# Moving the stores of the finished sparse-batch outputs from the Sync queue to the Activation queue

A Trainium2 kernel in raw Bass, reviewed for correctness before it was run.

## The reference

~~~python
import numpy as np
import jax
import jax.numpy as jnp
def _softmax(x, axis=-1):
    return jax.nn.softmax(x, axis=axis)
def _gelu(x):
    return jax.nn.gelu(x, approximate=True)
def _silu(x):
    return jax.nn.silu(x)
def _sigmoid(x):
    return jax.nn.sigmoid(x)
def _layernorm(x, axis=-1, eps=1e-05):
    m = jnp.mean(x, axis=axis, keepdims=True)
    v = jnp.var(x, axis=axis, keepdims=True)
    return (x - m) / jnp.sqrt(v + eps)
def _scatter_add(tgt, idx, src, axis=0):
    return tgt.at[idx].add(src)
def _segment_sum(src, seg, n):
    return jax.ops.segment_sum(src, seg, n)
kernel_name = 'mk_seq_postln_d1_jaxref_r4_88f30e'
def setup_inputs(seed: int=0):
    np.random.seed(seed)
    _w = jnp.asarray
    def _L0_attn_setup():
        import jax, jax.numpy as jnp
        import numpy as np
        import math
        DIM = 256
        NUM_HEADS = 16
        HEAD_DIM = DIM // NUM_HEADS
        MAX_BIAS = 8.0
        SCALE = HEAD_DIM ** (-0.5)
        def _alibi_slopes(n):
            def pow2(n):
                start = 2.0 ** (-2.0 ** (-(math.log2(n) - 3)))
                return [start * start ** i for i in range(n)]
            if math.log2(n).is_integer():
                return pow2(n)
            c = 2 ** math.floor(math.log2(n))
            return pow2(c) + _alibi_slopes(2 * c)[0::2][:n - c]
        def _rotate_half(t):
            t1, t2 = jnp.split(t, 2, axis=-1)
            return jnp.concatenate([-t2, t1], axis=-1)
        key = jax.random.key(seed)
        k1, k2, k3, k4 = jax.random.split(key, 4)
        B, N, C = (2, 512, DIM)
        x = jax.random.normal(k1, (B, N, C), dtype=jnp.float32)
        qkv_w = jax.random.normal(k2, (3 * C, C), dtype=jnp.float32) * C ** (-0.5)
        proj_w = jax.random.normal(k3, (C, C), dtype=jnp.float32) * C ** (-0.5)
        proj_b = jax.random.normal(k4, (C,), dtype=jnp.float32) * 0.01
        slopes = jnp.asarray(np.array(_alibi_slopes(NUM_HEADS), dtype=np.float32))
        return {'x': x, 'qkv_w': qkv_w, 'proj_w': proj_w, 'proj_b': proj_b, 'slopes': slopes}
    _L0_attn_in = _L0_attn_setup()
    def _L0_ffn_setup():
        import jax, jax.numpy as jnp
        import numpy as np
        E = 8
        K = 2
        key = jax.random.key(seed)
        ks = jax.random.split(key, 8)
        B, T, d = (4, 512, 256)
        h = 4 * d // E
        s = 0.02
        X = jax.random.normal(ks[0], (B, T, d), jnp.float32)
        routing_W = jax.random.normal(ks[1], (E, d), jnp.float32) * s
        expert_bias = jnp.zeros((E,), jnp.float32)
        sW1 = jax.random.normal(ks[2], (d, h), jnp.float32) * s
        sb1 = jnp.zeros((h,), jnp.float32)
        sW2 = jax.random.normal(ks[3], (h, d), jnp.float32) * s
        sb2 = jnp.zeros((d,), jnp.float32)
        rW1 = jax.random.normal(ks[4], (E, d, h), jnp.float32) * s
        rb1 = jnp.zeros((E, h), jnp.float32)
        rW2 = jax.random.normal(ks[5], (E, h, d), jnp.float32) * s
        rb2 = jnp.zeros((E, d), jnp.float32)
        return dict(X=X, routing_W=routing_W, expert_bias=expert_bias, sW1=sW1, sb1=sb1, sW2=sW2, sb2=sb2, rW1=rW1, rb1=rb1, rW2=rW2, rb2=rb2)
    _L0_ffn_in = _L0_ffn_setup()
    _d = {'L0_attn_x': _L0_attn_in['x'], 'L0_attn_qkv_w': _L0_attn_in['qkv_w'], 'L0_attn_proj_w': _L0_attn_in['proj_w'], 'L0_attn_proj_b': _L0_attn_in['proj_b'], 'L0_attn_slopes': _L0_attn_in['slopes'], 'L0_ffn_routing_W': _L0_ffn_in['routing_W'], 'L0_ffn_expert_bias': _L0_ffn_in['expert_bias'], 'L0_ffn_sW1': _L0_ffn_in['sW1'], 'L0_ffn_sb1': _L0_ffn_in['sb1'], 'L0_ffn_sW2': _L0_ffn_in['sW2'], 'L0_ffn_sb2': _L0_ffn_in['sb2'], 'L0_ffn_rW1': _L0_ffn_in['rW1'], 'L0_ffn_rb1': _L0_ffn_in['rb1'], 'L0_ffn_rW2': _L0_ffn_in['rW2'], 'L0_ffn_rb2': _L0_ffn_in['rb2']}
    _x0 = _d['L0_attn_x']
    _d['L0_attn_x'] = jax.random.normal(jax.random.fold_in(jax.random.key(seed), 1), (16, 512, 256), dtype=_x0.dtype)
    del _x0
    return _d
def reference(L0_attn_x, L0_attn_qkv_w, L0_attn_proj_w, L0_attn_proj_b, L0_attn_slopes, L0_ffn_routing_W, L0_ffn_expert_bias, L0_ffn_sW1, L0_ffn_sb1, L0_ffn_sW2, L0_ffn_sb2, L0_ffn_rW1, L0_ffn_rb1, L0_ffn_rW2, L0_ffn_rb2):
    def _L0_attn_ref(x, qkv_w, proj_w, proj_b, slopes):
        import jax, jax.numpy as jnp
        import numpy as np
        import math
        DIM = 256
        NUM_HEADS = 16
        HEAD_DIM = DIM // NUM_HEADS
        MAX_BIAS = 8.0
        SCALE = HEAD_DIM ** (-0.5)
        def _alibi_slopes(n):
            def pow2(n):
                start = 2.0 ** (-2.0 ** (-(math.log2(n) - 3)))
                return [start * start ** i for i in range(n)]
            if math.log2(n).is_integer():
                return pow2(n)
            c = 2 ** math.floor(math.log2(n))
            return pow2(c) + _alibi_slopes(2 * c)[0::2][:n - c]
        def _rotate_half(t):
            t1, t2 = jnp.split(t, 2, axis=-1)
            return jnp.concatenate([-t2, t1], axis=-1)
        B, N, C = x.shape
        H, D = (NUM_HEADS, HEAD_DIM)
        qkv = (x @ qkv_w.T).reshape(B, N, 3, H, D).transpose(2, 0, 3, 1, 4)
        q, k, v = (qkv[0], qkv[1], qkv[2])
        inv_freq = 1.0 / 10000.0 ** (jnp.arange(0, D, 2, dtype=jnp.float32) / D)
        freqs = jnp.arange(N, dtype=jnp.float32)[:, None] * inv_freq[None, :]
        sin = jnp.tile(jnp.sin(freqs), (1, 2))
        cos = jnp.tile(jnp.cos(freqs), (1, 2))
        q = q * cos + _rotate_half(q) * sin
        k = k * cos + _rotate_half(k) * sin
        attn = jnp.einsum('bhqd,bhkd->bhqk', q, k) * SCALE
        pos = jnp.arange(N, dtype=jnp.float32)
        diff = pos[None, :] - pos[:, None]
        diff = jnp.where(diff > 0, 0.0, diff)
        alibi = diff[None, :, :] * slopes[:, None, None] * MAX_BIAS
        attn = attn + alibi[None]
        w = jax.nn.softmax(attn, axis=-1)
        out = jnp.einsum('bhqk,bhkd->bhqd', w, v)
        out = out.transpose(0, 2, 1, 3).reshape(B, N, C)
        return out @ proj_w.T + proj_b
    def _L0_ffn_ref(X, routing_W, expert_bias, sW1, sb1, sW2, sb2, rW1, rb1, rW2, rb2):
        import jax, jax.numpy as jnp
        import numpy as np
        E = 8
        K = 2
        B, T, d = X.shape
        shared = jax.nn.silu(X @ sW1 + sb1) @ sW2 + sb2
        logits = jnp.einsum('btd,ed->bte', X, routing_W) + expert_bias
        activation = jnp.sqrt(jax.nn.softplus(logits))
        top_vals, top_idx = jax.lax.top_k(activation, K)
        combine = jnp.sum(jax.nn.one_hot(top_idx, E, dtype=X.dtype) * top_vals[..., None], axis=-2)
        Xf = X.reshape(-1, d)
        cf = combine.reshape(-1, E)
        hdn = jax.nn.silu(jnp.einsum('nd,edh->enh', Xf, rW1) + rb1[:, None, :])
        y = jnp.einsum('enh,ehd->end', hdn, rW2) + rb2[:, None, :]
        routed = jnp.einsum('ne,end->nd', cf, y).reshape(B, T, d)
        return shared + routed
    x = L0_attn_x
    x = _layernorm(x + _L0_attn_ref(x, L0_attn_qkv_w, L0_attn_proj_w, L0_attn_proj_b, L0_attn_slopes), axis=-1)
    x = _layernorm(x + _L0_ffn_ref(x, L0_ffn_routing_W, L0_ffn_expert_bias, L0_ffn_sW1, L0_ffn_sb1, L0_ffn_sW2, L0_ffn_sb2, L0_ffn_rW1, L0_ffn_rb1, L0_ffn_rW2, L0_ffn_rb2), axis=-1)
    return x
_drawn_inputs = setup_inputs
def setup_inputs(seed=0):
    import zlib
    import numpy as np
    out = dict(_drawn_inputs(seed))
    spreads = {'L0_ffn_expert_bias': (0.0, 0.1),
     'L0_ffn_sb1': (0.0, 0.732),
     'L0_ffn_sb2': (0.0, 0.1),
     'L0_ffn_rb1': (0.0, 0.501),
     'L0_ffn_rb2': (0.0, 0.1)}
    factors = {'L0_attn_proj_b': 4.119}
    for name, (base, spread) in spreads.items():
        noise = np.random.default_rng([zlib.crc32(name.encode()), seed]).standard_normal(out[name].shape)
        drawn = base * np.exp(spread * noise) if base else spread * noise
        out[name] = jnp.asarray(drawn.astype(out[name].dtype))
    for name, factor in factors.items():
        out[name] = (out[name] * factor).astype(out[name].dtype)
    return out
~~~

## The kernel before

This version passed the check below.

Parts that the change does not touch are left out, as marked.

~~~python
from contextlib import ExitStack
import numpy as np
import concourse.bass as bass
from concourse import mybir
ALU = mybir.AluOpType
ACT = mybir.ActivationFunctionType
F32 = mybir.dt.float32
BF16 = mybir.dt.bfloat16
F16 = mybir.dt.float16
F32R = mybir.dt.float32r
U32 = mybir.dt.uint32
AX = mybir.AxisListType.X
NB, T, C = 16, 512, 256
H, D = 16, 16
E = 8
NC = NB * 32
LAG = 14
APART = tuple(range(32))
PV = (1, 3)
EPS = 1e-5
NBOUND = 7
SWAP = [(i // 16) * 16 + (i % 16 + 8) % 16 for i in range(32)]
QK = ((-23, -22), (-18, -17), (-11, -7), (-5, -1))
SHUFFLE = (2, 2, 2, 2)
ROPE = (1, 1, 1, 3, 3)
PARTS_OUT = 5
V = ((10, 12), (15, 17))
XT_LOAD = -41
X_LOAD = 43
ASSEMBLE = -6
M_SPLIT, M_OUT, M_IN = (-1, -1, 2)
EVAC = 24
SUMS_OUT, SUMS_IN, RECIP, REC_OUT, REC_IN, SCALE = (2, 2, 5, 5, 6, 8)
PAIR = 11
BIASX = 55
PROJ = ((58, 61), (65, 65))
RESIDUAL = (61, 65)
VAR1 = 66
NORM1 = (68, 68)
TURN = (69, 71)
ROUTE = 72
LOGITS = 73
LOGITS_ADD = 73
TOP2 = (74, 75)
RANK = 77
PLACE = 77
SCATTER = (78, 79, 80, 81, 82, 83, 84, 85)
UP = (77, 78)
GATE = 83
DOWN = (87, 89)
BASE_OUT = 93
EXPS = 76
SOFTPLUS = (78, 99)
POW = 104
LAST_EXPS, LAST_SOFTPLUS, LAST_POW = (78, (80, 81), 85)
LOADB, TURNB, UPB, GATEB, DOWNB, STOREB = (-2, 0, 1, 2, 3, 4)
GROUPS = (6, 6, 2)
BLOCKS_AT = ((90, 4.0, 25, 250, 4.0), (92, 2.0, 27, 146, 3.0), (92, 1.0, 11, 103, 2.0))
FINALS_AT = ((278, 13), (158, 5), (125, 6))
DENSE = 2
DENSE_AT = ((93, 1), (86, 1))
LOADD, GATED, DOWND = (-5, 1, 2)
WEIGHTS, VAR3, NORM3, OUTD = (0, 24, 25, 27)
BASE_IN, GATHER, ADD, VAR2, NORM2, OUT = (-1, (1, 2, 2, 4), (3, 4, 5, 6), 6, 8, 8)
LATE, PREP, PADS = 11, (18, 20, 22, 24), 40
WARM = (5, 6, 4, 4, 5)
NG = 3
NX = 4
LEAD = D - 1
FIRST, LAST = -36, NC + 200
SPARSE = NB - DENSE
ROWS = 256
REGION = ROWS + 512 * max(GROUPS)
ALL_GROUPS = GROUPS + (1,) * DENSE
GROUP_OF = [g for g, n in enumerate(ALL_GROUPS) for _ in range(n)]
LAST_OF = [sum(ALL_GROUPS[:g + 1]) - 1 for g in range(len(ALL_GROUPS))]
NBLOCKS = [4 * n + E - 1 for n in GROUPS]
FIRST_BLOCK = [sum(NBLOCKS[:g]) for g in range(len(GROUPS) + 1)]
JMAX, TMAX = max(NBLOCKS), 2 * max(GROUPS)
BLOCK_OF = {32 * LAST_OF[g] + (at + int(j * per) if j < n else at2 + int((j - n) * per2)): FIRST_BLOCK[g] + j
            for g, (at, per, n, at2, per2) in enumerate(BLOCKS_AT) for j in range(NBLOCKS[g])}
FINAL_OF = {32 * LAST_OF[g] + at + int(k * per): LAST_OF[g] + 1 - GROUPS[g] + k
            for g, (at, per) in enumerate(FINALS_AT) for k in range(GROUPS[g])}
DENSE_OF = {32 * (SPARSE + k) + at + x * per: E * k + x for k, (at, per) in enumerate(DENSE_AT) for x in range(E)}
BANK = ([(("down", j), DOWN[j], DOWN[j]) for j in range(2)] + [(("qk", i), QK[i][0], QK[i][-1]) for i in range(4)]
# ... lines 86 to 89 left out
BANKB = [(("downb", 0), DOWNB), (("upb", 0), UPB), (("turnb", 0), TURNB)]
# ... lines 91 to 105 left out
LOAD_BLOCKS, LOAD_EXPERTS = loads(BLOCK_OF, LOADB, DOWNB), loads(DENSE_OF, LOADD, DOWND)
def block_due(s, at):
    return BLOCK_OF.get(s - at, -1)
def final_due(s, at):
    return FINAL_OF.get(s - at, -1)
def dense_due(s, at):
# ... lines 112 to 129 left out
def _build(nc, ctx, A, out):
    def sb(name, shape, dt=F32):
        return ctx.enter_context(nc.sbuf_tensor(name, shape, dt))
    def ps(name, shape, dt=F32):
        return ctx.enter_context(nc.psum_tensor(name, shape, dt))
    def dr(name, shape, dt):
        return nc.dram_tensor(name, shape, dt, kind="Internal").ap()
    def sem(name):
        return ctx.enter_context(nc.semaphore(name))
# ... lines 139 to 212 left out
    gg = [sb(f"gg{i}", [128, 2, C]) for i in range(3)]
    bs = [sb(f"bs{i}", [128, 4, C]) for i in range(2)]
    pS = ps("pS", [128, 2, T])
    pT = ps("pT", [128, 2, T])
# ... lines 217 to 231 left out
    raw_q, sh_q = (gg[i][:, :, :].rearrange("p k c -> p (k c)") for i in range(2))
    parts_q = bs[0][:, :, :].rearrange("p (k t) c -> p k (t c)", k=2)
    hot = ee[:, 1, 0, 0:H]
    bpos = ee[:, 0, 0:4, :].rearrange("p a t -> p (a t)")[:, 0:30 * 64].rearrange("p (r e) -> p r e", e=64)
# ... lines 236 to 248 left out
    rows_w, pad_w, base_w = sem("rows_w"), sem("pad_w"), sem("base_w")
    out_w = [sem(f"out_w{i}") for i in range(2)]
    y_w = [sem(f"y_w{i}") for i in range(3)]
    bs_in = [sem(f"bs_in{i}") for i in range(2)]
# ... lines 253 to 270 left out
    s_lg, s_u, s_sp, s_act, s_both, s_pos, s_tab, s_posy = (
        sem(n) for n in ("s_lg", "s_u", "s_sp", "s_act", "s_both", "s_pos", "s_tab", "s_posy"))
    s_th, s_hs, s_thb, s_hb, s_add, s_o = (sem(n) for n in ("s_th", "s_hs", "s_thb", "s_hb", "s_add", "s_o"))
    G = bank_uses()
    SETS = 6
    GROUP_OF_BLOCK = [g for g, n in enumerate(NBLOCKS) for _ in range(n)]
# ... lines 277 to 303 left out
    def _(e):
# ... lines 305 to 386 left out
            j = q - FIRST_BLOCK[g]
            if j == 0:
                e.wait_ge(s_tab, g + 1)
                e.wait_ge(rows_w, 16 * 8 * (LAST_OF[g] + 1))
                e.wait_ge(pad_w, 32)
            row = e.value_load(tab[0:1, g, j:j + 1], min_val=0, max_val=E * REGION - ROWS)
            wrow = e.value_load(tab[0:1, g, JMAX + j:JMAX + j + 1], min_val=0, max_val=(E - 1) * 128)
            if q >= NX:
                e.wait_ge(g_full[bk("turnb", 0, q - NX)], full("turnb", 0, q - NX))
            e.dma_start(xg[q % NX][:, :, :], d_x[g % 2][bass.ds(row, ROWS), :].rearrange("(p k) c -> p k c", k=2)
                        ).then_inc(xg_in[q % NX], 16)
            if q > 3:
                e.wait_ge(g_full[bk("downb", 0, q - 4)], full("downb", 0, q - 4))
            e.dma_start(wb[q % 4][:, :], A["wb"][bass.ds(wrow, 128), :]).then_inc(wb_in[q % 4], 16)
            if q == 0:
                e.wait_ge(rb_w, 32)
            e.dma_start(rb2[q % 4][0:2, :], d_rb[bass.ds(wrow, 2), :]).then_inc(wb_in[q % 4], 16)
        def load_expert(n):
            x = n % E
            if n > 3:
                e.wait_ge(s_yd, n - 3)
            else:
                e.wait_ge(rb_w, 32)
                e.wait_ge(g_full[bk("v", 1, NB - 1)], full("v", 1, NB - 1))
                e.wait_ge(p_w, 16 * (4 * NB - 1))
            e.dma_start(wbd[n % 4], A["wb"][x * 128:x * 128 + 128, 0:512]).then_inc(wbd_in[n % 4], 16)
            e.dma_start(rbd[n % 4][0:2, :], d_rb[x * 128:x * 128 + 2, :]).then_inc(wbd_in[n % 4], 16)
        def base_in(b):
            e.wait_ge(base_w, 16 * (b + 1))
            if b > 1:
                e.wait_ge(out_w[b % 2], 16 * (b // 2))
            e.dma_start(bs[b % 2][:, :, :], d_base[b].rearrange("(t p) c -> p t c", p=128)).then_inc(bs_in[b % 2], 16)
        w_ = A["qkv_wT"].rearrange("(c p) n -> p c n", p=128)
        e.dma_start(wqkv[:, :, 256:384], w_[:, :, 256:384]).then_inc(l_k0, 16)
        load_xT(0)
        e.dma_start(wqkv[:, :, 0:128], w_[:, :, 0:128]).then_inc(l_q0, 16)
        e.dma_start(rope[:, 0, :], A["k_cos"]).then_inc(l_rope, 16)
        e.dma_start(rope[:, 1, :], A["k_sin"]).then_inc(l_rope, 16)
        e.dma_start(wqkv[:, :, 384:768], w_[:, :, 384:768]).then_inc(l_qkv, 16)
        e.dma_start(wqkv[:, :, 128:256], w_[:, :, 128:256]).then_inc(l_qkv, 16)
        e.wait_ge(s_bias, 1)
        bias_out(slice(0, 32), slice(0, 4))
        e.wait_ge(b_w, 32)
        bias_rows(e, 0)
        for s in range(FIRST, LAST):
            if (g := (s - M_OUT) // 8 - 1) >= 0 and (s - M_OUT) % 8 == 0 and g < 4 * NB:
                m_out(g)
            if (g := (s - M_IN) // 8 - 1) >= 0 and (s - M_IN) % 8 == 0 and g < 4 * NB:
                m_rows_in(g)
            for g in range(4):
                if (b := due(s, EVAC + SUMS_OUT + 8 * g)) >= 0:
                    sums_out(4 * b + g)
                if (b := due(s, EVAC + SUMS_IN + 8 * g)) >= 0:
                    sums_in(4 * b + g)
                if (b := due(s, EVAC + REC_OUT + 8 * g)) >= 0:
                    rec_out(4 * b + g)
                if (b := due(s, EVAC + REC_IN + 8 * g)) >= 0:
                    rec_rows(4 * b + g)
            if s == 3:
                load_xT(1)
            if s == LATE:
                e.dma_start(idf[:, :], A["k_idf"]).then_inc(l_id, 16)
                load_x(0)
                e.dma_start(wp[:, :, :], A["wp"]).then_inc(l_w, 16)
                e.dma_start(pb[:, :], A["pb"].rearrange("(a c) -> a c", a=1).broadcast_to([128, C])).then_inc(l_w, 16)
                e.dma_start(w1[:, :, :], A["w1"]).then_inc(l_w, 16)
                e.dma_start(w2[:, :], A["w2"]).then_inc(l_w, 16)
                e.dma_start(rw[:, :, :], A["rwT"]).then_inc(l_w, 16)
                e.dma_start(b1[:, :], A["b1"]).then_inc(l_w, 16)
                e.dma_start(bias2[0][E:E + 1, :], A["sb2"].rearrange("(a c) -> a c", a=1)).then_inc(l_w, 16)
                for t in range(4):
                    e.dma_start(ebb[:, t, :], A["eb"].rearrange("(a c) -> a c", a=1).broadcast_to([128, E])).then_inc(l_w, 16)
                e.dma_start(bias2[0][0:E, :], A["rb2"]).then_inc(l_w, 16)
                e.dma_start(wkey[:, :, :], A["k_key"]).then_inc(l_w, 16)
                e.dma_start(before[:, :, :], A["k_before"]).then_inc(l_w, 16)
                e.dma_start(run0[:, :], A["k_run"]).then_inc(l_w, 16)
                e.dma_start(tk[:, :], A["k_tk"]).then_inc(l_w, 16)
                e.dma_start(th[:, 0:128], A["k_on2"]).then_inc(l_w, 16)
                e.dma_start(bd[:, :], A["b1s"]).then_inc(l_bd, 16)
            if s == PREP[3]:
                e.wait_ge(s_rb, 2)
                e.wait_ge(s_zero, 1)
                for k in range(2):
                    e.dma_start(d_rb.rearrange("(x r) c -> r x c", r=128)[k], bias2[1 + k]).then_inc(rb_w, 16)
                e.wait_ge(rb_w, 32)
                e.dma_start(sb2[0:2, :], d_rb[E * 128:E * 128 + 2, :]).then_inc(rb_in, 16)
            if s == PADS:
                for i in range(2):
                    e.dma_start(d_x[i].rearrange("(x r) c -> r x c", x=E)[0:ROWS],
                                A["x"][0, 0:ROWS].rearrange("r (x c) -> r x c", x=1).broadcast_to([ROWS, E, C])
                                ).then_inc(pad_w, 16)
            for q in LOAD_BLOCKS.get(s, ()):
                load_block(q)
            for i in range(4):
                if (b := due(s, QK[i][-1] + SHUFFLE[i] + PARTS_OUT)) >= 0:
                    parts_out(b, i)
                    if 4 * b + i == 1:
                        e.wait_ge(p_k0, 16)
                        key_rows(0)
            if (g := (s - ASSEMBLE) // 8) >= 0 and (s - ASSEMBLE) % 8 == 0 and g < 4 * NB:
                assemble(g)
            if (b := due(s, XT_LOAD)) > 1:
                load_xT(b)
            if (b := due(s, X_LOAD)) > 0:
                load_x(b)
            if 0 <= (b := due(s, BASE_OUT)) < SPARSE:
                base_out(b)
            for n in LOAD_EXPERTS.get(s, ()):
                load_expert(n)
            if (k := last_due(s, OUTD)) >= 0:
                e.wait_ge(s_od, k + 1)
                e.dma_start(out[SPARSE + k].rearrange("(t p) c -> p t c", p=128), x1[(SPARSE + k) % 2][:, :, :]
                            ).then_inc(out_d, 16)
            if (b := final_due(s, BASE_IN)) >= 0:
                base_in(b)
            if (b := final_due(s, OUT)) >= 0:
                e.wait_ge(s_o, b + 1)
                e.dma_start(out[b].rearrange("(t p) c -> p t c", p=128), bs[b % 2][:, :, :]).then_inc(out_w[b % 2], 16)
        for i in range(2):
            e.wait_ge(out_w[i], 16 * ((SPARSE + 1 - i) // 2))
        e.wait_ge(out_d, 16 * DENSE)
    @block.tensor
    def _(e):
        def warm(n):
            for _ in range(n):
                e.matmul(pT[:, 0, 0:C], zb[:, 0:128], zb[:, 0:C], start=True, stop=True)
        def score_wait(s):
            if s == 0:
                warm(WARM[3])
                e.wait_ge(p_w, 16)
                warm(WARM[4])
            g = s // 8
            e.wait_ge(qk_in[g % 4], group_in(g))
            if s == 0:
                e.wait_ge(l_tri, 32)
                e.wait_ge(s_slope, 4)
        def score_rows(s, k):
            if s > 0:
                e.wait_ge(s_max, 2 * (s - 1) + k + 1)
            g, i, t, hh = s // 8, (s // 4) % 2, 2 * (s % 2) + k, (s // 2) % 2
            r = slice(64 * hh, 64 * hh + 62)
            e.matmul(pS[:, k, :], qa[g % 4][r, i, t * 128:t * 128 + 128].bitcast(F32R),
                     ka[g % 4][r, i, :].bitcast(F32R), start=True, stop=False)
        def score_block(s, k, a):
            i, t, hh = (s // 4) % 8, 2 * (s % 2) + k, (s // 2) % 2
            r, c0 = slice(64 * hh, 64 * hh + 64), t * 128 + 64 * a
            last = e.matmul(pS[:, k, c0:c0 + 64], tri[r, a, :], mAB[r, 1, i, :], start=False, stop=(a == 1))
            if a == 1:
                last.then_inc(s_s, 1)
        def turned_wait(d):
            g = d // 8
            e.wait_ge(m_in[g % 2], 64 * (g // 2 + 1))
        def turned_rows(d, k):
            if d > 0:
                e.wait_ge(s_exp, 2 * (d - 1) + k + 1)
            g, kt, i, hh = d // 8, 2 * (d // 4 % 2) + k, d % 2, d // 2 % 2
            r = slice(64 * hh, 64 * hh + 64)
            e.matmul(pT[:, k, :], ka[g % 4][r, i, kt * 128:kt * 128 + 128].bitcast(F32R),
                     qa[g % 4][r, i, :].bitcast(F32R), start=True, stop=False)
        def turned_block(d, k, a):
            kt, i, hh = 2 * (d // 4 % 2) + k, 2 * (d // 8 % 4) + d % 2, d // 2 % 2
            r, c0 = slice(64 * hh, 64 * hh + 64), kt * 128 + 64 * a
            last = e.matmul(pT[:, k, c0:c0 + 64], tri[r, 2 + a, :], mAB[r, 0, i, :], start=False, stop=(a == 1))
            if a == 1:
                last.then_inc(s_t, 1)
        def weighted_values(w, k):
            g, b = w // 2, w // 8
            if k == 0:
                e.wait_ge(s_exp, 8 * w + 8)
                e.wait_ge(g_free[bk("v", w % 2, b)], full("v", w % 2, b))
                if w % 2 == 0 and g > 0:
                    e.wait_ge(s_ev, g)
            kt = 2 * (w % 2) + k
            for hh in range(4):
                h = (g % 4) * 4 + hh
                r0, m = ((LEAD + 1, D + 1), (0, 32))[g % 2]
                last = e.matmul(pV[32 * hh:32 * hh + m, :], vv[b % 2][:, 17 * kt + r0:17 * kt + r0 + m, h],
                                ee[:, k, (4 * w + 2 * (hh % 2) + hh // 2) % 7, :], start=(kt == 0), stop=(kt == 3))
            if k == 1:
                last.then_inc(s_pv, 1)
        def bank(job, i, b):
            n = G[(job, i), b][1]
            if n:
                e.wait_ge(g_free[bk(job, i, b)], n)
            return pG[bk(job, i, b)]
        def qk(b, i, c):
            half_, side = i // 2, 1 - i % 2
            col = side * 256 + half_ * 128
            if c == 0:
                if b == 0 and i > 1:
                    warm(WARM[i - 1])
                bank("qk", i, b)
                e.wait_ge(l_xT, 16 * (b + 1))
                if b == 0 and side == 0:
                    e.wait_ge(s_qscale, half_ + 1)
                if b == 0 and side == 1:
                    e.wait_ge((l_k0, l_qkv)[half_], (16, 32)[half_])
            last = e.matmul(pG[bk("qk", i, b)][:, :], wqkv[:, c, col:col + 128], xT[b % 2][:, c, :],
                            start=(c == 0), stop=(c == 1))
            if c == 1:
                last.then_inc(g_full[bk("qk", i, b)], 1)
        def v(b, j, t):
            if t == 0:
                bank("v", j, b)
            for c in range(2):
                last = e.matmul(pG[bk("v", j, b)][:, t * C:(t + 1) * C],
                                xT[b % 2][:, c, (2 * j + t) * 128:(2 * j + t + 1) * 128],
                                wqkv[:, c, 512:768], start=(c == 0), stop=(c == 1))
            if t == 1:
                last.then_inc(g_full[bk("v", j, b)], 1)
        def proj(b, j, t):
            if t == 0:
                bank("proj", j, b)
                e.wait_ge(s_pair, 2 * b + 2)
                if b == 0:
                    e.wait_ge(l_w, 272)
            for p in range(2):
                last = e.matmul(pG[bk("proj", j, b)][:, t * C:(t + 1) * C],
                                pvs[:, (4 * b + 2 * p) % SETS, (2 * j + t) * 128:(2 * j + t + 1) * 128],
                                wp[:, p, :], start=(p == 0), stop=(p == 1))
            if t == 1:
                last.then_inc(g_full[bk("proj", j, b)], 1)
        def turn(b, c):
            p = bank("turn", c, b)
            e.wait_ge(s_x1, b + 1)
            if b == 0:
                e.wait_ge(l_id, 16)
            for t in range(4):
                last = e.transpose(p[:, t * 128:t * 128 + 128], x1[b % 2][:, t, c * 128:c * 128 + 128], idf[:, :])
            last.then_inc(g_full[bk("turn", c, b)], 1)
        def route(b):
            p = bank("route", 0, b)
            for c in range(2):
# ... lines 620 to 772 left out
    def _(e):
# ... lines 774 to 956 left out
        def exponents(g):
            N = 8 * ALL_GROUPS[g]
# ... lines 959 to 1008 left out
        def add_experts(b, t):
            k = 4 * b + t
            x_ = bs[b % 2][:, t, :]
            if t == 0:
                e.wait_ge(s_act, GROUP_OF[b] + 1)
# ... lines 1014 to 1098 left out
        for s in range(FIRST, LAST):
# ... lines 1100 to 1143 left out
            for t in range(4):
                if (b := final_due(s, ADD[t])) >= 0:
                    add_experts(b, t)
            if (b := final_due(s, VAR2)) >= 0:
                variances(b, 1)
            if (k := last_due(s, WEIGHTS)) >= 0:
# ... lines 1150 to 1168 left out
    def _(e):
# ... lines 1170 to 1174 left out
                e.wait_ge(b_w, 64)
            h = (d // 8 % 4) * 4 + j
            if (d + LAG) % 32 in APART:
                for k in range(2):
                    e.wait_ge(s_t, 2 * d + k + 1)
                    e.activation(ee[:, k, d % 7, :], pT[:, k, :], ACT.Exp, scale=slp[:, 6, h:h + 1]).then_inc(s_exp, 1)
            else:
                e.wait_ge(s_t, 2 * d + 2)
                e.activation(ee[:, :, d % 7, :], pT[:, :, :], ACT.Exp, scale=slp[:, 6, h:h + 1]).then_inc(s_exp, 2)
        def evacuate(g):
            e.wait_ge(s_pv, 2 * g + 2)
            if g >= SETS:
                e.wait_ge(g_full[bk("proj", 1, (g - SETS) // 4)], full("proj", 1, (g - SETS) // 4))
            e.copy(pvs[:, g % SETS, :], pV[:, :]).then_inc(s_ev, 1)
        def qk(b, i):
            e.wait_ge(g_full[bk("qk", i, b)], full("qk", i, b))
            n = 4 * b + i
            if n > 1:
                e.wait_ge(s_part, n - 1 if n == 2 else n)
            e.copy(raw_q if n == 1 else raw[:, :], pG[bk("qk", i, b)][:, :]).then_inc(g_free[bk("qk", i, b)], 1)
        def v(b, j):
            e.wait_ge(g_full[bk("v", j, b)], full("v", j, b))
            if b == 0:
                e.wait_ge(s_set, 1)
            if b > 1:
                e.wait_ge(s_pv, 8 * (b - 1))
            r0 = LEAD + 34 * j
            e.copy(vv[b % 2][:, r0:r0 + 34, :].rearrange("p (k d) h -> p k h d", k=2)[:, :, :, 1:17],
                   pG[bk("v", j, b)][:, :].rearrange("p (k h d) -> p k h d", k=2, h=H)).then_inc(g_free[bk("v", j, b)], 1)
        def turn(b, c):
            e.wait_ge(g_full[bk("turn", c, b)], full("turn", c, b))
            if b > 1:
                e.wait_ge(g_full[bk("up", 0, b - 2)], full("up", 0, b - 2))
            e.copy(x1T[b % 2][:, c, :], pG[bk("turn", c, b)][:, :]).then_inc(g_free[bk("turn", c, b)], 1)
        def route(b):
            e.wait_ge(g_full[bk("route", 0, b)], full("route", 0, b))
            e.copy(lgT[:, :], pG[bk("route", 0, b)][:, 0:128]).then_inc(g_free[bk("route", 0, b)], 1)
        def norm1(b, j):
            if j == 0:
                e.wait_ge(s_pow[0], b + 1)
                if b > 1:
                    e.wait_ge(base_w, 16 * (b - 1))
            for t in range(2 * j, 2 * j + 2):
                last = e.activation(x1[b % 2][:, t, :], z[:, t, :], ACT.Identity, bias=off[:, 0, t:t + 1],
                                    scale=rs[:, 0, t:t + 1])
            if j == 1:
                last.then_inc(s_x1, 1)
        def norm2(b):
            e.wait_ge(s_pow[1], b + 1)
            for t in range(4):
                last = e.activation(bs[b % 2][:, t, :], bs[b % 2][:, t, :], ACT.Identity, bias=off[:, 1, t:t + 1],
                                    scale=rs[:, 1, t:t + 1])
            last.then_inc(s_o, 1)
        def up(b):
            e.wait_ge(g_full[bk("up", 0, b)], full("up", 0, b))
            if b > 0:
                e.wait_ge(s_hs, b)
            e.activation(zb[:, :], pG[bk("up", 0, b)][:, :], ACT.Identity, bias=b1[:, 0:1]).then_inc(g_free[bk("up", 0, b)], 1)
            e.wait_ge(g_free[bk("up", 0, b)], full("up", 0, b))
            e.activation(th[:, :], zb[:, :], ACT.Tanh, scale=0.5).then_inc(s_th, 1)
        def norm3(k):
            e.wait_ge(s_pow[2], k + 1)
            x_ = x1[(SPARSE + k) % 2]
            for t in range(4):
                last = e.activation(x_[:, t, :], x_[:, t, :], ACT.Identity, bias=off[:, 2, t:t + 1], scale=rs[:, 2, t:t + 1])
            last.then_inc(s_od, 1)
        def up_expert(n):
            e.wait_ge(g_full[bk("upd", 0, n)], full("upd", 0, n))
            if n > 1:
                e.wait_ge(s_yd, n - 1)
            else:
                e.wait_ge(g_full[bk("qk", 3, NB - 1)], full("qk", 3, NB - 1))
                e.wait_ge(g_full[bk("v", 1, NB - 1)], full("v", 1, NB - 1))
                e.wait_ge(l_bd, 16)
            e.activation(zbd[n % 2], pG[bk("upd", 0, n)][:, :], ACT.Identity, bias=bd[:, n % E:n % E + 1]
                         ).then_inc(g_free[bk("upd", 0, n)], 1)
            e.wait_ge(g_free[bk("upd", 0, n)], full("upd", 0, n))
            e.activation(thd[n % 2], zbd[n % 2], ACT.Tanh, scale=0.5).then_inc(s_thd, 1)
        def turn_block(q):
            e.wait_ge(g_full[bk("turnb", 0, q)], full("turnb", 0, q))
            if q > 1:
                e.wait_ge(g_full[bk("upb", 0, q - 2)], full("upb", 0, q - 2))
            e.copy(xgT[q % 2][:, :, :].rearrange("p c r -> p (c r)"), pG[bk("turnb", 0, q)][:, :]
                   ).then_inc(g_free[bk("turnb", 0, q)], 1)
        def up_block(q):
            e.wait_ge(g_full[bk("upb", 0, q)], full("upb", 0, q))
            if q > 1:
                e.wait_ge(g_full[bk("downb", 0, q - 2)], full("downb", 0, q - 2))
            e.activation(zbb[q % 2][:, :], pG[bk("upb", 0, q)][:, 0:ROWS], ACT.Identity, bias=wb[q % 4][:, 512:513]
                         ).then_inc(g_free[bk("upb", 0, q)], 1)
            e.wait_ge(g_free[bk("upb", 0, q)], full("upb", 0, q))
            e.activation(thb[q % 2][:, :], zbb[q % 2][:, :], ACT.Tanh, scale=0.5).then_inc(s_thb, 1)
        def down_block(q):
            e.wait_ge(g_full[bk("downb", 0, q)], full("downb", 0, q))
            if q > 2:
                e.wait_ge(y_w[q % 3], 16 * (q // 3))
            e.mul(yb[q % 3][:, :, :].rearrange("p k c -> p (k c)"), pG[bk("downb", 0, q)][:, :], 0.5
                  ).then_inc(g_free[bk("downb", 0, q)], 1)
        def store_block(q):
            g = GROUP_OF_BLOCK[q]
            j = q - FIRST_BLOCK[g]
            e.wait_ge(g_free[bk("downb", 0, q)], full("downb", 0, q))
            e.dma_start(d_y[g][j * ROWS:(j + 1) * ROWS, :].rearrange("(p k) c -> p k c", k=2), yb[q % 3][:, :, :]
                        ).then_inc(y_w[q % 3], 16)
        e.dma_start(sl[:, :], A["slopes"].rearrange("(a h) -> a h", a=1).broadcast_to([128, H])).then_inc(l_sl, 16)
        e.dma_start(hot, A["k_hot"]).then_inc(l_pos, 16)
        e.dma_start(bpos[0:32], A["k_pos"][0:32]).then_inc(l_pos, 16)
        e.dma_start(bpos[32:128], A["k_pos"][32:128]).then_inc(l_pos2, 16)
        e.dma_start(tri[:, :, :], A["k_tri"]).then_inc(l_tri, 16)
        e.dma_start(msk, A["k_msk"]).then_inc(l_tri, 16)
        for s in range(FIRST, LAST):
            if 0 <= s - LAG < NC:
                exps(s - LAG)
            if (q := block_due(s, STOREB)) >= 0:
                store_block(q)
            for g in range(4):
                if (b := due(s, EVAC + 8 * g)) >= 0:
                    evacuate(4 * b + g)
            for i in range(4):
                if (b := due(s, QK[i][-1])) >= 0:
                    qk(b, i)
                    if 4 * b + i == 1:
                        e.wait_ge(s_slp, 1)
                        e.wait_ge(l_pos2, 16)
                        for r in (slice(32, 64), slice(64, 128)):
                            for r0 in (0, 21):
                                e.activation(bpos[r, r0:r0 + 7, :], bpos[r, r0:r0 + 7, :], ACT.Copy, scale=slc[r, 0:1]
                                             ).then_inc(s_bias2, 1)
                    if 4 * b + i == 2:
                        e.wait_ge(p_w, 16)
                        query_rows(e, 0, range(1, 2))
                    if 4 * b + i == 3:
                        query_rows(e, 1, range(1, 2))
                        e.wait_ge(b_w, 64)
                        bias_rows(e, 1)
            for j in range(2):
                if (b := due(s, V[j][-1])) >= 0:
                    v(b, j)
            for c in range(2):
                if (b := due(s, TURN[c])) >= 0:
                    turn(b, c)
            if (b := due(s, ROUTE)) >= 0:
                route(b)
            for j in range(2):
                if (b := due(s, NORM1[j])) >= 0:
                    norm1(b, j)
            if (g := group_due(s, EXPS, LAST_EXPS)) >= 0:
                e.wait_ge(s_lg, g + 1)
                e.activation(sp[:, 2, 0:8 * ALL_GROUPS[g]], sp[:, 1, 0:8 * ALL_GROUPS[g]], ACT.Exp).then_inc(s_u, 1)
            if (b := final_due(s, NORM2)) >= 0:
                norm2(b)
            if (b := due(s, UP[1])) >= 0:
                up(b)
            if (n := dense_due(s, 0)) >= 0:
                up_expert(n)
            if (k := last_due(s, NORM3)) >= 0:
                norm3(k)
            if (q := block_due(s, DOWNB)) >= 0:
                down_block(q)
            if (q := block_due(s, UPB)) >= 0:
                up_block(q)
            if (q := block_due(s, TURNB)) >= 0:
                turn_block(q)
    @block.gpsimd
    def _(e):
        steps = 4
        def rotate(n, k):
            r = steps * (n - 3)
            if k == 0:
                e.wait_ge(s_sh, n + 1)
                e.tensor_tensor(raw[:, :], raw[:, :], rope[:, 0, :], ALU.mult).then_inc(s_rope, 1)
            if k == 1:
                e.tensor_tensor(sh[:, :], sh[:, :], rope[:, 1, :], ALU.mult).then_inc(s_rope, 1)
            if k == 2:
                e.wait_ge(s_rope, r + 2)
                e.tensor_tensor(raw[:, :], raw[:, :], sh[:, :], ALU.add).then_inc(s_rope, 1)
            if k == 3:
                e.wait_ge(s_rope, r + 3)
                e.wait_ge(p_w, 16 * (n - 1))
                e.tensor_copy(parts[:, 0, :].bitcast(F32R), raw[:, :]).then_inc(s_rope, 1)
            if k == 4:
                e.wait_ge(s_rope, r + 4)
                e.tensor_tensor(parts[:, 1, :].bitcast(F32R), raw[:, :], parts[:, 0, :], ALU.subtract).then_inc(s_part, 1)
        rsts = [0]
        def rstd(b, k):
            e.wait_ge(s_ve[k], b + 1)
            if b:
                e.wait_ge((s_x1, s_o, s_od)[k], b)
            e.tensor_tensor(rs[:, k, :], ve[:, k, :], minus[:, :], ALU.pow).then_inc(s_rst, 1)
            rsts[0] += 1
            e.wait_ge(s_rst, rsts[0])
            e.tensor_tensor(off[:, k, :], nm[:, k, :], rs[:, k, :], ALU.mult).then_inc(s_pow[k], 1)
        def scatter(b, k):
            g = GROUP_OF[b]
            n, t = divmod(k, 4)
            if k == 0:
                e.wait_ge(s_x1, b + 1)
                e.wait_ge(s_pos, b + 1)
                if g > 1 and b == LAST_OF[g - 1] + 1:
                    for i in range(NX):
                        e.wait_ge(xg_in[i], 16 * ((FIRST_BLOCK[g - 1] + NX - 1 - i) // NX))
            e.indirect_dma_start(d_x[g % 2], bass.IndirectOffsetOnAxis(pos[:, b % 2, n, t:t + 1], 0),
                                 x1[b % 2][:, t, :], None).then_inc(rows_w, 16)
        def gather(b, t):
            g, k = GROUP_OF[b], 4 * b + t
            for i in range(3):
                e.wait_ge(y_w[i], 16 * ((FIRST_BLOCK[g + 1] + 2 - i) // 3))
            e.wait_ge(s_posy, g + 1)
            if k > 2:
                e.wait_ge(s_add, k - 2)
            for n in range(2):
                e.indirect_dma_start(gg[k % 3][:, n, :], None, d_y[g],
                                     bass.IndirectOffsetOnAxis(posy[:, b, n, t:t + 1], 0)).then_inc(gg_in[k % 3], 16)
        def add_pair(p):
            e.wait_ge(s_att, 2 * p + 2)
            g = 2 * p
            e.tensor_tensor(pvs[:, g % SETS, :], pvs[:, g % SETS, :], pvs[:, (g + 1) % SETS, :], ALU.add).then_inc(s_pair, 1)
        def add_bias(b):
            e.wait_ge(l_x, 16 * (b + 1))
            if b == 0:
                e.wait_ge(l_w, 272)
            e.tensor_tensor(z[:, :, :], z[:, :, :], pb[:, :].rearrange("p (t c) -> p t c", t=1).broadcast_to([128, 4, C]),
                            ALU.add).then_inc(s_zb, 1)
        e.memset(rb[:, :, :], 0.0).then_inc(s_rz, 1)
        e.wait_ge(s_rz, 1)
        e.wait_ge(s_part, 2)
        e.wait_ge(s_slp, 1)
        e.wait_ge(l_tri, 32)
        for half_ in range(2):
            r = slice(64 * half_, 64 * half_ + 64)
            c_ = slp[r, 2, :].rearrange("p (i c a) -> p c i a", c=2, a=1)[:, half_].broadcast_to([64, 8, 64])
# ... lines 1406 to 1409 left out
        for s in range(FIRST, LAST):
# ... lines 1411 to 1425 left out
            for t in range(4):
                if (b := final_due(s, GATHER[t])) >= 0:
                    gather(b, t)
            for i in range(4):
                for k in range(5):
                    if 4 * (b := due(s, QK[i][-1] + SHUFFLE[i] + ROPE[k])) + i > 2:
                        rotate(4 * b + i, k)
            if (b := final_due(s, VAR2)) >= 0:
                rstd(b, 1)
            if (k := last_due(s, VAR3)) >= 0:
                rstd(k, 2)
def tables():
# ... lines 1438 to 1453 left out
    t["k_tri"] = np.tile(tri, (2, 1, 1)).astype(bf)
    t["k_msk"] = -np.tile(np.stack([below, k[None, :] <= k[:, None]], 1), (2, 1, 1)).astype(f)
# ... lines 1456 to 1460 left out
    t["k_pos"] = np.tile(pos, (16, 1, 1)).astype(f)
# ... lines 1462 to 1470 left out
def kernel(**inputs):
# ... lines 1472 to 1493 left out
    for n, v in a.items():
        v = np.ascontiguousarray(v)
        arrays["in_" + n] = v
        aps[n] = nc.dram_tensor("in_" + n, v.shape, mybir.dt.from_np(v.dtype), kind="ExternalInput").ap()
    out = nc.dram_tensor("out_0", (NB, T, C), F32, kind="ExternalOutput").ap()
# ... lines 1499 to 1502 left out
~~~

## The change

The normalised output of each sparse batch sits in `bs[b % 2]` and is stored to `out[b]`. The change takes this store off the Sync engine's instruction stream, which already carries most loads, row shuffles and expert-block loads. It issues the store from the Activation engine, next to the existing `store_block` stores. The semaphores keep their roles: `s_o` says that the batch is normalised, and `out_w` says that the buffer is free for the next `base_in`.

~~~diff
--- before.py
+++ after.py
@@ -498,11 +498,8 @@
                 e.dma_start(out[SPARSE + k].rearrange("(t p) c -> p t c", p=128), x1[(SPARSE + k) % 2][:, :, :]
                             ).then_inc(out_d, 16)
             if (b := final_due(s, BASE_IN)) >= 0:
                 base_in(b)
-            if (b := final_due(s, OUT)) >= 0:
-                e.wait_ge(s_o, b + 1)
-                e.dma_start(out[b].rearrange("(t p) c -> p t c", p=128), bs[b % 2][:, :, :]).then_inc(out_w[b % 2], 16)
         for i in range(2):
             e.wait_ge(out_w[i], 16 * ((SPARSE + 1 - i) // 2))
         e.wait_ge(out_d, 16 * DENSE)
     @block.tensor
@@ -1286,8 +1283,11 @@
             if 0 <= s - LAG < NC:
                 exps(s - LAG)
             if (q := block_due(s, STOREB)) >= 0:
                 store_block(q)
+            if (b := final_due(s, OUT)) >= 0:
+                e.wait_ge(s_o, b + 1)
+                e.dma_start(out[b].rearrange("(t p) c -> p t c", p=128), bs[b % 2][:, :, :]).then_inc(out_w[b % 2], 16)
             for g in range(4):
                 if (b := due(s, EVAC + 8 * g)) >= 0:
                     evacuate(4 * b + g)
             for i in range(4):
~~~

## The check

The check is the build for the chip, then a run in the instruction-level simulator with its race detector on. The run must end, and the outputs must be finite and agree with the reference within bounds. The ways it can end:

A. it passes
B. a data race: two accesses to the same memory (SBUF, PSUM or DRAM) that nothing orders, a PSUM bank conflict among them
C. a semaphore race: a wait that different increments can meet, or an increment or clear that is not ordered with a wait and can change what the wait sees
D. deadlock or hang: instructions wait on each other for ever, whether the build finds the cycle, the simulator stops, or the run times out
E. NaN or inf turns up in an output or on the way
F. wrong values: finite, but they differ from the reference by more than the check allows
G. a read of memory that was never written or still holds another tile's data, or an access out of bounds
H. the build refuses the kernel: no space, an operand or instruction that the hardware rules do not allow, or a check of the builder such as low-precision accumulation
I. the chip stops the program with an error

## The review, before the run

**Order inside the Activation stream (greatest risk).** The moved code is:

`if (b := final_due(s, OUT)) >= 0: e.wait_ge(s_o, b + 1)`

It stands directly after `store_block(q)`, near the top of the Activation engine's body for step `s`. The producer of `s_o` is `norm2(b)`, which ends in `last.then_inc(s_o, 1)`. That function is also Activation code, called near the end of the same body: `if (b := final_due(s, NORM2)) >= 0: norm2(b)`.

The constants are `BASE_IN, GATHER, ADD, VAR2, NORM2, OUT = (-1, (1, 2, 2, 4), (3, 4, 5, 6), 6, 8, 8)`. `NORM2` and `OUT` are both 8, and `final_due` looks up `FINAL_OF` at `s - at`. Both conditions therefore fire at the same step for the same `b`.

With numbers: `LAST_OF[0]` is 5 and `FINALS_AT[0]` is `(278, 13)`, so batch 0 has key 32·5 + 278 = 438. Both events fall on step 446, well inside `LAST` = 712. At step 446 the Activation stream is:

1. `exps(432)` and any `store_block`.
2. `wait_ge(s_o, 1)` and the store of batch 0.
3. Evacuations and the other copies.
4. `norm2(0)`, the first instruction that raises `s_o`.

An engine's stream runs in order, so a wait at item 2 cannot be met by item 4 of the same stream. `s_o` is still 0. No other increment of `s_o` is visible. `rstd(b, 1)` waits for `s_o >= b`, which fits exactly one increment per batch from `norm2`, so a hidden second source is very unlikely.

In the old place the wait stood on Sync, a different stream, and the equal offsets were harmless.

**What stops after that.** Activation no longer runs `exps(433)` and later, so `s_exp` stops. The Tensor engine's `weighted_values` and `turned_rows` then wait for ever. GpSimd stops at `rstd(1, 1)`, which needs `s_o >= 1`. Sync stops at the latest at `base_in(2)`, which needs `out_w[0] >= 16`. Every engine ends in a wait.

**`bs` reuse.** `base_in(b)` on Sync overwrites `bs[b % 2]` after `e.wait_ge(out_w[b % 2], 16 * (b // 2))`. That wait still covers the store from the other queue. For `b` = 2 it asks for 16, the completion of batch 0's store. This is sound if the store is issued.

**Data visibility.** The store reads `bs` after a wait on `s_o`, which is attached to the last of four in-order activations. The ordering is right in kind; only its position is wrong.

**Counts.** There are 14 sparse batches, so each `out_w[i]` gets 7 increments of 16. The closing Sync wait, `16 * ((SPARSE + 1 - i) // 2)`, asks for 112 on both. This matches. Each semaphore has at most one store in flight, because `base_in(b)` waits for the previous one.

**Legality and shapes.** The Activation queue already issues plain stores (`store_block`) and loads. The access patterns and dtypes are unchanged, and nothing is cast. No SBUF or PSUM is added.

**Numerics and uninitialised reads.** No arithmetic changed. The dense batches' stores from `x1` stay on Sync behind `s_od`.

**Races.** No new pair of accesses is unordered. The new order is too strict rather than too loose.

**Least trusted place:** the `final_due(s, OUT)` block ahead of `norm2` in the Activation loop. Placing the block after the `norm2(b)` call, or making `OUT` at least 9, would remove the self-wait.

Chances: A 2%, B 1%, C 1%, D 95%, E 0%, F 0%, G 0%, H 1%, I 0%.

Forecast: D

## The result

The version deadlocked.

~~~text
DeadlockException: Deadlock detected!
simulate(): machine quiescent with 11 timeline(s) still parked — deadlock:
  core 0 I-16182: parked on SemWait { wait: SyncWait { sync_type: semaphore, id: 165, ant_name: Some("g_free1"), wait_mode: sem_ge_imm, wait_value: Some(109), wait_reg: None }, receive_overhead_ns: 12 }
  core 0 I-22694: parked on SemWait { wait: SyncWait { sync_type: semaphore, id: 155, ant_name: Some("s_s"), wait_mode: sem_ge_imm, wait_value: Some(897), wait_reg: None }, receive_overhead_ns: 7 }
  core 0 I-22696: parked on DeviceAcquire { device: Engine { engine: DVE, component: WAIT_STAGE }, role: OTHER, parts: DeviceParts { mask: 65535, mode: 0 } }
  core 0 I-22698: parked on DeviceAcquire { device: Engine { engine: DVE, component: WAIT_STAGE }, role: OTHER, parts: DeviceParts { mask: 65535, mode: 0 } }
  core 0 I-22700: parked on DeviceAcquire { device: Engine { engine: DVE, component: WAIT_STAGE }, role: OTHER, parts: DeviceParts { mask: 65535, mode: 0 } }
  core 0 I-22702: parked on DeviceAcquire { device: Engine { engine: DVE, component: WAIT_STAGE }, role: OTHER, parts: DeviceParts { mask: 65535, mode: 0 } }
  core 0 I-22704: parked on DeviceAcquire { device: Engine { engine: DVE, component: WAIT_STAGE }, role: OTHER, parts: DeviceParts { mask: 65535, mode: 0 } }
  core 0 I-22706: parked on DeviceAcquire { device: Engine { engine: DVE, component: WAIT_STAGE }, role: OTHER, parts: DeviceParts { mask: 65535, mode: 0 } }
  core 0 I-27429: parked on SemWait { wait: SyncWait { sync_type: semaphore, id: 219, ant_name: Some("s_o"), wait_mode: sem_ge_imm, wait_value: Some(1), wait_reg: None }, receive_overhead_ns: 4 }
  core 0 I-29820: parked on SemWait { wait: SyncWait { sync_type: semaphore, id: 185, ant_name: Some("s_ve0"), wait_mode: sem_ge_imm, wait_value: Some(13), wait_reg: None }, receive_overhead_ns: 8 }
  core 0 I-3467: parked on SemWait { wait: SyncWait { sync_type: semaphore, id: 160, ant_name: Some("s_ev"), wait_mode: sem_ge_imm, wait_value: Some(54), wait_reg: None }, receive_overhead_ns: 0 }
  Core 0: ACT waits for an instruction of its own.
  Core 0: ACT is stuck at I-27429 (DMACopy, kernel.py:1289): s_o (Sem219) is 0 and must be >= 1. ACT I-27434 (Activation, kernel.py:1222) would add 1, but comes 4 instructions after this wait, on the same engine; 13 more instructions would add to it.
  Core 0: SP is stuck at I-3467 (DMACopy, kernel.py:362): s_ev (Sem160) is 53 and must be >= 54. ACT I-27463 (TensorCopy, kernel.py:1185) would add 1, but comes 22 instructions after I-27429, where ACT is stuck; 10 more instructions would add to it.
[cut]
~~~

## The repair

A later version passed the same check. Against the failing version:

~~~diff
--- before.py
+++ after.py
@@ -1278,21 +1278,18 @@
         e.dma_start(bpos[0:32], A["k_pos"][0:32]).then_inc(l_pos, 16)
         e.dma_start(bpos[32:128], A["k_pos"][32:128]).then_inc(l_pos2, 16)
         e.dma_start(tri[:, :, :], A["k_tri"]).then_inc(l_tri, 16)
         e.dma_start(msk, A["k_msk"]).then_inc(l_tri, 16)
         for s in range(FIRST, LAST):
             if 0 <= s - LAG < NC:
                 exps(s - LAG)
             if (q := block_due(s, STOREB)) >= 0:
                 store_block(q)
-            if (b := final_due(s, OUT)) >= 0:
-                e.wait_ge(s_o, b + 1)
-                e.dma_start(out[b].rearrange("(t p) c -> p t c", p=128), bs[b % 2][:, :, :]).then_inc(out_w[b % 2], 16)
             for g in range(4):
                 if (b := due(s, EVAC + 8 * g)) >= 0:
                     evacuate(4 * b + g)
             for i in range(4):
                 if (b := due(s, QK[i][-1])) >= 0:
                     qk(b, i)
                     if 4 * b + i == 1:
                         e.wait_ge(s_slp, 1)
                         e.wait_ge(l_pos2, 16)
@@ -1317,18 +1314,21 @@
                 route(b)
             for j in range(2):
                 if (b := due(s, NORM1[j])) >= 0:
                     norm1(b, j)
             if (g := group_due(s, EXPS, LAST_EXPS)) >= 0:
                 e.wait_ge(s_lg, g + 1)
                 e.activation(sp[:, 2, 0:8 * ALL_GROUPS[g]], sp[:, 1, 0:8 * ALL_GROUPS[g]], ACT.Exp).then_inc(s_u, 1)
             if (b := final_due(s, NORM2)) >= 0:
                 norm2(b)
+            if (b := final_due(s, OUT)) >= 0:
+                e.wait_ge(s_o, b + 1)
+                e.dma_start(out[b].rearrange("(t p) c -> p t c", p=128), bs[b % 2][:, :, :]).then_inc(out_w[b % 2], 16)
             if (b := due(s, UP[1])) >= 0:
                 up(b)
             if (n := dense_due(s, 0)) >= 0:
                 up_expert(n)
             if (k := last_due(s, NORM3)) >= 0:
                 norm3(k)
             if (q := block_due(s, DOWNB)) >= 0:
                 down_block(q)
             if (q := block_due(s, UPB)) >= 0:
~~~

## Which parts matter

Each of these was run through the same check:

- only the part of the repair at lines 1287 to 1289 (from `if (b := final_due(s, OUT)) >= 0:`) of the failing version: deadlocked, as before
- only the part of the repair at lines 1326 to 1326 (from `if (b := due(s, UP[1])) >= 0:`) of the failing version: deadlocked, as before

## Why

**The fault.** The moved block stands in the Activation engine's loop body, directly after `store_block(q)`:

`if (b := final_due(s, OUT)) >= 0:` / `e.wait_ge(s_o, b + 1)` / `e.dma_start(out[b]...`

The increment of `s_o` stands lower in the same body. It is the call `if (b := final_due(s, NORM2)) >= 0: norm2(b)`, whose last line is `last.then_inc(s_o, 1)`.

Both offsets are 8 in `BASE_IN, GATHER, ADD, VAR2, NORM2, OUT = (-1, (1, 2, 2, 4), (3, 4, 5, 6), 6, 8, 8)`. The store and the normalisation of one batch therefore fall on the same trip. The first key of `FINAL_OF` is 32·5 + 278 = 438, for batch 0, so the trip is `s` = 446.

In code order the waiter comes first and its only source second, in one stream. Activation waits for `s_o >= 1` and cannot reach the instruction that would raise it.

**The message.** ACT is stuck at I-27429, "DMACopy, kernel.py:1289", with `s_o` at 0. I-27434, "Activation, kernel.py:1222", would add 1 but "comes 4 instructions after this wait, on the same engine". Four is the number of activations in `norm2`, so nothing else lies between on that trip. "13 more instructions would add to it" makes 14 increments, one for each of the `SPARSE` batches.

**The other engines are downstream.**
- SP needs `s_ev >= 54` and sees 53. The source is an ACT TensorCopy at kernel.py:1185, 22 instructions after the stuck one. With the 10 further ones that makes 11, and 53 + 11 = 64 is the count of evacuations. The waiting SP line, 362, is left out above.
- The wait `s_s >= 897` is 2·448 + 1, so it is for the `k` = 0 half of score step 448, which the Tensor engine produces. The parked DVE instructions go with it.
- The wait on `s_ve0 >= 13` is that of `rstd(12, 0)` on GpSimd.
- The wait on `g_free1 >= 109` is the Tensor engine's by elimination. Which job it belongs to, and which copy should have freed the bank, is not shown, because the bank assignment is left out and the message is cut.

**The repair.** It removes the block from its early place and puts the same three lines directly after the `norm2(b)` call. The wait then follows its increment in Activation's stream, and the store is still issued on the same trip. This cures the cycle: the wait stays and keeps the store behind the last activation. No other line changed.

**Both parts are needed.**
- With only the insertion, the early copy still waits ahead of `norm2`, so the same cycle remains.
- With only the removal, no visible line raises `out_w`. `base_in(2)` on Sync needs `out_w[0] >= 16`, and the closing Sync waits need 112 on each. That run also deadlocked. Its message is not printed, so the exact wait where it stopped is inferred.

The review's other remedy, `OUT` of at least 9, would put the store on a later trip than its `norm2`. It was not run.

## On a chip

A chip would hang as well: Activation would wait on `s_o` before issuing the store and never reach the `norm2` instructions that raise it. This rests on the code's order, on the Trainium skill's page on DMA, which says that the wait of a DMA is taken on the issuing sequencer before dispatch, and on its page on debugging hangs, which names unsatisfiable semaphore waits as a cause of hangs; no chip run is shown.

## The review in hindsight

The review chose D and named the cause. The deciding step was to compare the two offsets, "`NORM2` and `OUT` are both 8", and then to list Activation's stream at step 446, where the wait came before `norm2(0)`. The tool confirmed the semaphore, its value and the engine.

The account of what stops afterwards is looser. "GpSimd stops at `rstd(1, 1)`" is wrong: the parked wait is `s_ve0 >= 13`, which is `rstd(12, 0)`. The printed constants hinted at this. `VAR1` = 66 suggests step 32·12 + 66 = 450 for batch 12, though the call itself is left out, while `rstd(1, 1)` is due at 451 + 6 = 457.

For the Tensor engine the review named `weighted_values` and `turned_rows` and spoke of `s_exp`. The run shows a wait on `g_free1` instead, whose job is not identified.

Sync's "at the latest at `base_in(2)`" holds as a bound; it stopped earlier, on `s_ev`. Item 3 of the stream, "Evacuations and the other copies", was empty on that trip, since the tool counts only four instructions up to the increment. None of this touches the verdict.

## What to carry to other kernels

When a DMA and its wait move from one engine's stream to another, find the instruction that raises the awaited semaphore and check whether it now sits in the same stream. If it does, and no other stream raises the semaphore far enough, it must stand earlier in program order, on that trip or an earlier one; equal step offsets that were harmless across two engines become a self-wait on one engine when the wait stands ahead of the increment in the body. In a deadlock report, start from the engine that waits for an instruction of its own, because the other parked engines may only be its consequences.
